# A change to a kernel

A Trainium2 kernel in raw Bass. Each change is traced through the code before it is run; then its result is given, and at the end why.

## The inputs

From the reference program:

~~~python
kernel_name = 'mk_decoder_postln_d2_seqx_r8_0c5b99'
~~~

The reference program's inputs, by name, type and shape:

~~~text
x: float32 [32, 64, 128]
ctx_1024: float32 [32, 64, 128]
L0_attn_Wq: float32 [128, 128]
L0_attn_Wk: float32 [128, 128]
L0_attn_Wv: float32 [128, 128]
L0_attn_Wo: float32 [128, 128]
L0_xattn_Wq: float32 [128, 128]
L0_xattn_Wk: float32 [128, 128]
L0_xattn_Wv: float32 [128, 128]
L0_xattn_Wp: float32 [128, 128]
L0_xattn_bp: float32 [128]
L0_xattn_ln_g: float32 [8]
L0_xattn_ln_b: float32 [8]
L0_ffn_w_gate: float32 [352, 128]
L0_ffn_w_up: float32 [352, 128]
L0_ffn_w_down: float32 [128, 352]
L1_attn_cpe1_w: float32 [128, 1, 3]
L1_attn_cpe1_b: float32 [128]
L1_attn_norm1_g: float32 [128]
L1_attn_norm1_b: float32 [128]
L1_attn_in_w: float32 [128, 128]
L1_attn_in_b: float32 [128]
L1_attn_actp_w: float32 [128, 128]
L1_attn_actp_b: float32 [128]
L1_attn_dwc_w: float32 [128, 1, 3]
L1_attn_dwc_b: float32 [128]
L1_attn_qk_w: float32 [128, 256]
L1_attn_qk_b: float32 [256]
L1_attn_lepe_w: float32 [128, 1, 3]
L1_attn_lepe_b: float32 [128]
L1_attn_out_w: float32 [128, 128]
L1_attn_out_b: float32 [128]
L1_attn_cpe2_w: float32 [128, 1, 3]
L1_attn_cpe2_b: float32 [128]
L1_attn_norm2_g: float32 [128]
L1_attn_norm2_b: float32 [128]
L1_attn_fc1_w: float32 [128, 512]
L1_attn_fc1_b: float32 [512]
L1_attn_fc2_w: float32 [512, 128]
L1_attn_fc2_b: float32 [128]
L1_xattn_Wq: float32 [128, 128]
L1_xattn_bq: float32 [128]
L1_xattn_Wk: float32 [128, 128]
L1_xattn_bk: float32 [128]
L1_xattn_Wv: float32 [128, 128]
L1_xattn_bv: float32 [128]
L1_xattn_Wo: float32 [128, 128]
L1_xattn_bo: float32 [128]
L1_ffn_W_router: float32 [128, 8]
L1_ffn_W_gate: float32 [8, 128, 256]
L1_ffn_b_gate: float32 [8, 256]
L1_ffn_W_up: float32 [8, 128, 256]
L1_ffn_b_up: float32 [8, 256]
L1_ffn_W_out: float32 [8, 256, 128]
L1_ffn_b_out: float32 [8, 128]
~~~

## The kernel

This version passes the check below. Parts that the changes do not touch are left out, as marked.

~~~python
from contextlib import ExitStack
import numpy as np
import concourse.bass as bass
from concourse import mybir
F32 = mybir.dt.float32
BF16 = mybir.dt.bfloat16
I32 = mybir.dt.int32
U32 = mybir.dt.uint32
ALU = mybir.AluOpType
ACT = mybir.ActivationFunctionType
AX = mybir.AxisListType.X
B, S, D = 32, 64, 128
H, DK = 16, 8
P = 128
TILES = 4
TOK = TILES * P
SEQ = TOK // S
XBANK = -(-SEQ * 128 // 512)
CHUNKS = B * S // TOK
# ... lines 20 to 22 left out
PAIRS = H // 2
EPS = 1e-5
# ... lines 25 to 28 left out
ABOVE_TIE = float(np.float32(1.0 - 2.0 ** -23))
MAGIC = 1.5 * 2.0 ** 22
COLS = ["x_ln_g", "x_ln_b", "cpe1_b", "n1_g", "n1_b", "in_b", "actp_b", "dwc_b", "q_b", "k_b", "lepe_b",
        "out_b", "cpe2_b", "n2_g", "n2_b", "fc2_b", "bq", "bk", "bv",
        "cpe1_w0", "cpe1_w1", "cpe1_w2", "dwc_w0", "dwc_w1", "dwc_w2", "lepe_w0", "lepe_w1", "lepe_w2",
        "cpe2_w0", "cpe2_w1", "cpe2_w2"]
COL = {n: k for k, n in enumerate(COLS)}
# ... lines 36 to 42 stand in the diff
    TAB[_n] = (_w, _w + _c)
# ... lines 44 to 50 stand in the diff
BLOCK_PE = steps("n_turned 1", "n_back 1", "in_proj 1", "act_proj 1", "lk_proj 1", "lq_proj 1", "v_turned 1",
                 "roped 1", "roped 2", "kv_sum 1", "l_den 1", "l_num 1", "att_turned 1", "out_proj 1",
                 "n_turned 2", "n_back 2", "fc1_done 1", "fc1_done 2", "fc1_done 3", "fc1_done 4", "fc2_done 1")
BLOCK_ACT = steps("conv_mid 1", "n_here 1", "y_here 1", "conv_mid 2", "act_here 1", "xi_here 1",
# ... lines 55 to 61 left out
ORDER = {
# ... lines 63 to 68 left out
    "act": (
        1, 1, 2, 2, 2, 1, 1, 2, 2, 1, 1, 1, 1, 1, 1, 1, 2, 1, 4, 2, 2, 1, 1, 2, 1, 4, 2, 1, 2, 2, 3, 3, 2,
        2, 3, 2, 2, 1, 1, 1, 3, 2, 1, 1, 1, 1, 2, 1, 1, 2, 1, 5, 1, 2, 4, 1, 1, 1, 2, 1, 1, 2, 1, 1, 1, 3,
        1, 1, 6, 1, 2, 1, 1, 1, 1, 6, 1, 1, 1, 1, 3, 1, 1, 1, 2, 6, 2, 1, 1, 1, 1, 1, 1, 1, 1, 1, 1, 1, 1,
        1, 4, 1, 1, 1, 2, 1, 1, 1, 1, 5, 2, 1, 3, 2, 2, 2, 1, 1, 2, 3, 1, 1, 1, 1, 1, 1, 1, 1, 1, 1, 1, 1,
        1, 1, 1, 1, 1, 1, 1, 3,),
    "dve": (
        1, 1, 4, 4, 2, 2, 2, 2, 4, 2, 4, 1, 2, 1, 7, 4, 3, 1, 4, 1, 1, 1, 3, 1, 1, 1, 5, 1, 2, 1, 4, 1, 3,
        1, 3, 1, 1, 17, 1, 1, 2, 10, 2, 1, 13, 3, 1, 14, 2, 2, 4, 2, 4, 1, 3, 1, 1, 2, 7, 4, 1, 2, 1, 2,
        10, 1, 1, 1, 2, 2, 4, 1, 1, 2, 5, 1, 3, 1, 3, 2, 2, 21, 3, 1, 1, 1, 1, 1, 1, 1, 1, 1, 1, 1, 4, 1,
        1, 1, 13, 1, 2, 1, 1, 1, 1, 1, 3, 1, 2, 1, 1, 1, 1, 1, 1, 1, 1, 1, 1, 1, 1, 1, 3, 1, 1, 1, 1, 2,
        1, 1, 1, 1, 1, 1, 3, 1, 2, 6, 1, 1, 1, 1, 1, 1, 2, 2, 1, 6, 2, 3, 1, 4, 1, 1, 1, 6, 1, 12, 2, 3,
        6, 2, 6, 2, 2, 1, 1, 1, 1, 2, 2, 2, 1, 11, 18, 6, 1, 12, 2, 3, 2, 2, 4, 2, 4, 1, 2, 1, 9, 4, 1, 2,
        1, 2, 5, 1, 3, 1, 3, 5, 3, 2, 2, 2, 4, 3, 2, 2, 1, 1, 1, 2, 1, 1, 3, 3, 2, 1, 1, 5, 1, 5, 1, 1, 1,
        2, 1, 4, 2, 1, 1, 2, 2, 1, 1, 2, 2, 1, 1, 2, 2, 1, 1, 2, 2, 1, 1, 2, 6, 1, 1, 1, 5, 1, 1, 13,),
    "pool": (
        1, 1, 4, 1, 2, 2, 2, 1, 1, 5, 4, 2, 4, 6, 6, 2, 2, 2, 2, 6, 2, 2, 9, 9, 4, 2, 4, 6, 8, 8,),
}
def spans_of(numbers):
    spans = []
    for n in sorted(numbers):
        if spans and spans[-1].stop == n:
            spans[-1] = range(spans[-1].start, n + 1)
# ... lines 92 to 94 left out
def weave(first, second, order):
    turns = (first, second)
    for k, count in enumerate(order):
        for _ in range(count):
# ... lines 99 to 101 left out
def at_once(program):
    for _ in program:
# ... lines 104 to 106 left out
def decoder(nc, x_in, ctx_in, mats_in, cols_in, fp4_gu_in, fp4_d_in, fc1_in, fc1b_in, fc2_in, bp_in, bo_in,
            router_in, wg_in, wu_in, eb_in, wo_in, bout_in, tables_in, cmask_in, identb_in, out):
    with ExitStack() as ctx:
        def sb(name, shape, dt=F32):
            return ctx.enter_context(nc.sbuf_tensor(name, shape, dt))
        def sem(name):
            return ctx.enter_context(nc.semaphore(name))
        cleared = []
        def placed(t, at, *shape):
            size = int(np.prod(shape))
            letters = "abc"[:len(t.shape) - 1]
            flat = t[(slice(None),) * len(t.shape)].rearrange(f"p {' '.join(letters)} -> p ({' '.join(letters)})")
            assert at + size <= flat.shape[1]
            names = "uvw"[:len(shape)]
            return flat[:, at:at + size].rearrange(f"p ({' '.join(names)}) -> p {' '.join(names)}",
                                                   **dict(zip(names, shape)))
        def signal(name):
            s = sem(name)
            cleared.append(s)
            return s
# ... lines 127 to 129 left out
        cmask = sb("cmask", [P, S], BF16)
# ... lines 131 to 147 left out
        ps = ctx.enter_context(nc.psum_tensor("ps", [P, 8, 512], F32))
        def stream(k):
            name = f"s{k}_"
            h = Stream()
            h.ps = ps[:, 4 * k:4 * k + 4, :]
            h.xin = sb(name + "xin", [P, TILES, P])
# ... lines 154 to 161 left out
            h.k4 = sb(name + "k4", [P, SEQ, GH, S])
            h.v2_all = sb(name + "v2", [P, SEQ * H + WINDOW - 2, DK + 1])
            h.v2 = h.v2_all[:, 0:SEQ * H, :].rearrange("p (b h) e -> p b h e", h=H)
            h.probs = sb(name + "probs", [P, 2, H, S])
            h.pT = sb(name + "pT", [P, 2, PAIRS, P])
            h.row_max = sb(name + "row_max", [P, 2, H])
            h.rden = sb(name + "rden", [P, 2, H])
# ... lines 169 to 173 left out
            h.rs = sb(name + "rs", [P, 2])
            h.t_cos = placed(h.pT, 0, TOK)
            h.t_sin = placed(h.pT, TOK, TOK)
# ... lines 177 to 183 stand in the diff
            h.qe = placed(work, QW, QW)
            h.xq = placed(work, 2 * QW, TILES, P)
            h.sg = placed(h.k4, 0, 2, FFN)
            h.hT = placed(h.k4, 2 * FFN, 2, FFN_PAD)
            h.hq = sb(name + "hq", [P, 2, FFN_PAD])
            h.a0, h.a1, h.xn, h.y0, h.y1, h.xi, h.lep = (placed(work, k * TOK, TOK) for k in range(7))
            h.e_q, h.e_k, h.q_rope = (placed(h.k4, k * TOK, TOK) for k in range(3))
            h.nt = placed(h.k4, 3 * TOK, TILES, P)
            h.l_q, h.l_k, h.act_res = h.qT, h.kT, placed(h.resid, 0, TOK)
            h.kvd = placed(h.pT, 0, SEQ, P)
            h.k_rope = placed(h.pT, 2 * TOK, TILES, P)
            h.att = placed(h.pT, 3 * TOK, TILES, P)
            h.gel = placed(h.probs, 0, HID // P, TOK)
# ... lines 197 to 201 left out
            h.kmd = sb(name + "kmd", [P, SEQ, H])
            h.zden = sb(name + "zden", [P, TILES * H])
# ... lines 204 to 210 left out
            h.esg = placed(h.k4, 0, 2, TOK)
            h.acc = placed(h.k4, 2 * TOK, TILES, P)
            h.ewT = placed(h.k4, 3 * TOK, TOK)[0:EXPERTS, :]
            h.ehid = placed(h.pT, 0, 2, 2, TOK)
# ... lines 215 to 223 left out
            h.q_proj = signal(name + "q_proj")
            h.k_proj = signal(name + "k_proj")
# ... lines 226 to 242 left out
            h.projected = signal(name + "projected")
            h.ct_turned = signal(name + "ct_turned")
            h.ct_here = signal(name + "ct_here")
# ... lines 246 to 251 stand in the diff
            h.gated = signal(name + "gated")
            h.silu_here = signal(name + "silu_here")
            h.hidden = signal(name + "hidden")
# ... lines 255 to 274 left out
            h.x_here = sem(name + "x_here")
            h.c_here = sem(name + "c_here")
# ... lines 277 to 279 left out
        fp4_gu = placed(streams[1].k4, 0, 2 * KC, P)
        fp4_d = placed(streams[1].k4, 2 * KC * P, FFN_PAD)
        def col(name):
            return cols[:, COL[name]:COL[name] + 1]
        def mat(name):
            return mats[:, MAT[name], :]
        def tab(name):
            a, b = TAB[name]
            return tabs[:, a:b]
        def seqs(t):
            return t.rearrange("p (b n) -> p b n", n=S)
        def tile(t):
            return slice(P * t, P * t + P)
        ident = tab("ident")
        mats_here = sem("mats_here")
        tabs_here = sem("tabs_here")
        mask_here = sem("mask_here")
        fp4_here = sem("fp4_here")
        late_here = sem("late_here")
        last_stored = sem("last_stored")
        zeros_set = sem("zeros_set")
        v_ones_set = sem("v_ones_set")
        conv_mids_set = sem("conv_mids_set")
        v_zeros_set = sem("v_zeros_set")
        consts_set = sem("consts_set")
        once = sem("once")
# ... lines 306 to 311 stand in the diff
        spans = spans_of([s.num for s in cleared])
        block = ctx.enter_context(nc.Block())
        @block.sync
        def _(sp):
            def tiles(dram, c, k):
                return dram.rearrange("(c k t p) d -> c k p t d", k=STREAMS, t=TILES, p=P)[c, k]
            def load(c, k):
                sp.dma_start(streams[k].cin[:, :, :], tiles(ctx_in, c, k)).then_inc(streams[k].c_here, 16)
                sp.dma_start(streams[k].xin[:, :, :], tiles(x_in, c, k)).then_inc(streams[k].x_here, 16)
            def prefetch(c):
                for k, h in enumerate(streams):
# ... lines 323 to 341 left out
            sp.dma_start(mats[:, :, :], mats_in).then_inc(mats_here, 16)
# ... lines 343 to 348 left out
            for dst, src in late:
                sp.dma_start(dst, src).then_inc(late_here, 16)
# ... lines 351 to 353 left out
            with sp.Fori(0, PASSES - 1) as c:
                prefetch(c + 1)
                close_pass()
                for k, h in enumerate(streams):
                    sp.dma_start(tiles(out, c, k), h.x[:, :, :]).then_inc(h.stored, 16)
                open_pass()
            for k, h in enumerate(streams):
# ... lines 361 to 365 left out
        def _(pe):
            def turn_x(h, sub, src, bank):
                yield
                for t in range(TILES):
                    if sub:
                        pe.wait_ge(h.x_new, (sub - 1) * TILES + t + 1)
                    ins = pe.transpose(h.ps[:, bank, tile(t)], src[:, t, :], ident)
                ins.then_inc(h.xt_turned, 1)
            def values(h, src, w, bank):
                for b in range(SEQ):
                    for half in range(2):
                        ins = pe.matmul(h.ps[S * half:S * half + S, bank + b // 4, tile(b % 4)],
                                        src[:, S * b:S * b + S], mat(w), start=True, stop=True)
                ins.then_inc(h.v_proj, 1)
            def attention_tiles(h, n, sub, causal, w_out, tail={}):
                base = n * TILES
                def turn_probs(t, part):
                    yield
                    pe.wait_ge(h.exped, base + t + 1)
                    if n or t or part:
                        pe.wait_ge(h.pT_here, 2 * (base + t) + part)
                    for j in range(4):
                        ins = pe.transpose(h.ps[:, 2, tile(j)],
                                           h.probs[:, t % 2, 8 * part + 2 * j:8 * part + 2 * j + 2, :]
                                           .rearrange("p h k -> p (h k)"), ident)
                    ins.then_inc(h.p_turned, 1)
                def score(t, part):
                    bank = part
                    if causal:
                        pe.matmul(h.ps[:, bank, :].rearrange("p (h k) -> p h k", k=S), identb[:, :],
                                  cmask[:, :].rearrange("p (o k) -> p o k", o=1).to_broadcast([P, 8, S]),
                                  start=True, stop=False, skip_group_check=True)
                    for g in (2 * part, 2 * part + 1):
                        for b in range(2):
                            sq = 2 * t + b
                            ins = pe.matmul(h.ps[S * b:S * b + S, bank, 256 * (g % 2):256 * (g % 2) + 256],
                                            h.q4[:, g, S * sq:S * sq + S],
# ... lines 403 to 405 left out
                for u in range(TILES + 5):
                    if 0 <= u - 4 < TILES:
# ... lines 408 to 411 left out
                        pe.matmul(h.ps[:, 3, P:2 * P], h.headsT[:, u % 2, :], mat(w_out),
# ... lines 413 to 424 left out
                    if 0 <= u - 3 < TILES:
# ... lines 426 to 429 left out
                        pe.transpose(h.ps[:, 3, 0:P], h.heads[:, (u - 3) % 2, :], ident).then_inc(h.heads_turned, 1)
# ... lines 431 to 460 left out
            def turn_heads(h, j):
                yield
                pe.wait_ge(h.hln, HEADS_NORM * (2 - j))
# ... lines 464 to 467 left out
            def self_attention(h):
# ... lines 469 to 476 left out
                pe.wait_ge(mats_here, 16)
# ... lines 478 to 480 left out
                pe.matmul(h.ps[:, 1, 0:TOK], mat("a0_qs"), h.xT[:, :], start=True, stop=True).then_inc(h.q_proj, 1)
                pe.matmul(h.ps[:, 2, 0:TOK], mat("a0_k"), h.xT[:, :], start=True, stop=True)
                pe.matmul(h.ps[:, 3, 0:TOK], mat("a0_ks"), h.xT[:, :], start=True, stop=True).then_inc(h.k_proj, 1)
# ... lines 484 to 499 left out
                yield from attention_tiles(h, 1, 1, False, "a1_o")
# ... lines 501 to 546 left out
            def linear_block(h):
# ... lines 548 to 554 left out
                pe.matmul(h.ps[:, 3, 0:TOK], mat("in"), h.xn[:, :], start=True, stop=True).then_inc(h.block_pe, 1)
                pe.matmul(h.ps[:, 0, 0:TOK], mat("actp"), h.xn[:, :], start=True, stop=True).then_inc(h.block_pe, 1)
                yield
                pe.wait_ge(h.block_act, BLOCK_ACT["xi_here 1"])
                pe.matmul(h.ps[:, 1, 0:TOK], mat("k"), h.xi[:, :], start=True, stop=True).then_inc(h.block_pe, 1)
                pe.matmul(h.ps[:, 2, 0:TOK], mat("q"), h.xi[:, :], start=True, stop=True).then_inc(h.block_pe, 1)
# ... lines 561 to 564 left out
                    ins = pe.matmul(h.ps[:, 0, tile(t)], h.l_k[:, tile(t)], tab("rope"), start=True, stop=True)
# ... lines 566 to 568 left out
                pe.matmul(h.ps[:, 1, 0:TOK], tab("rope"), h.l_q[:, :], start=True, stop=True).then_inc(h.block_pe, 1)
# ... lines 570 to 591 left out
                for t in range(TILES):
                    ins = pe.transpose(h.ps[:, 2, tile(t)], h.att[:, t, :], ident)
# ... lines 594 to 596 left out
                pe.matmul(h.ps[:, 3, 0:TOK], mat("out"), h.y0[:, :], start=True, stop=True).then_inc(h.block_pe, 1)
                pe.matmul(h.ps[:, 1, 0:TOK], mat("a2_k"), h.cT[:, :], start=True, stop=True).then_inc(h.k_proj, 1)
# ... lines 599 to 630 left out
                for t in range(TILES):
                    ins = pe.transpose(h.ps[:, 1, tile(t)], h.y1[:, tile(t)], ident)
                ins.then_inc(h.projected, TILES)
            def causal_cross_attention(h):
# ... lines 635 to 637 left out
                pe.matmul(h.ps[:, 0, 0:TOK], mat("a2_q"), h.xT[:, :], start=True, stop=True).then_inc(h.q_proj, 1)
                yield from attention_tiles(h, 2, 4, True, "a2_o")
            def experts(h):
# ... lines 641 to 657 left out
                for n in range(2 * EXPERTS):
# ... lines 659 to 661 left out
                    for k, w in enumerate((wg, wu)):
# ... lines 663 to 665 left out
                    if n == 1:
                        yield
                        pe.wait_ge(h.ew_here, 1)
                        for t in range(TILES):
                            ins = pe.transpose(h.ps[0:EXPERTS, 3, tile(t)], h.ew[:, t, :], ident)
# ... lines 671 to 689 left out
            for c in range(2 * KC):
                pe.transpose(ps[:, c // 4, tile(c % 4)], fp4_gu[:, c, :], ident)
            for c in range(KC):
# ... lines 693 to 698 stand in the diff
                pe.wait_ge(opened["pe"], 1)
                pe.sem_clear(opened["pe"])
                weave(network(streams[0]), network(streams[1]), ORDER["pe"])
                pe.drain().then_inc(through["pe"], 1)
        @block.scalar
        def _(act):
            def take_x(h, n, bank):
                yield
                act.wait_ge(h.xt_turned, n)
                act.activation(h.xT[:, :], h.ps[:, bank, 0:TOK], ACT.Copy).then_inc(h.xt_here, 1)
            def take_values(h, n, bank):
# ... lines 710 to 712 left out
                for half in range(2):
                    rows = slice(S * half, S * half + S)
                    for q in range(XBANK):
                        ins = act.activation(
                            h.v2[rows, 4 * q:4 * q + 4, half::2, 0:DK],
                            h.ps[rows, bank + q, :].rearrange("p (b j s d) -> p b j s d", b=4, s=2, d=DK)[:, :, :, half, :],
                            ACT.Copy)
                ins.then_inc(h.v2_here, 1)
            def spread_queries(h, n):
# ... lines 722 to 724 left out
                for g in range(GROUPS):
                    rows = slice(32 * g, 32 * g + 32)
                    ins = act.activation(h.q4[rows, g, :], h.qT[rows, :], ACT.Copy)
                ins.then_inc(h.q4_here, 1)
            def spread_keys(h, n):
                yield
                act.wait_ge(h.k_here, n + 1)
                for m in range(GH):
                    ins = act.activation(h.k4[:, :, m, :], seqs(h.kT[:, :]), ACT.Copy, scale=tab("member")[:, m:m + 1])
# ... lines 734 to 741 stand in the diff
                act.activation(dst[:, :], h.ps[:, j, 0:TOK], ACT.Identity, scale=col("x_ln_g"), bias=col("x_ln_b")).then_inc(sig, 1)
            def attention_tiles(h, n, bias=None, tail={}):
                base = n * TILES
                def take_probs(t, part):
                    yield
                    act.wait_ge(h.p_turned, 2 * (base + t) + part + 1)
                    if t >= 2:
                        act.wait_ge(h.mixed, base + t - 1)
                    act.activation(h.pT[:, t % 2, 4 * part:4 * part + 4, :].rearrange("p j q -> p (j q)"), h.ps[:, 2, :],
                                   ACT.Copy).then_inc(h.pT_here, 1)
                for u in range(TILES + 5):
                    if 0 <= u - 1 < TILES:
                        yield from take_probs(u - 1, 0)
                    if 0 <= u - 3 < TILES:
                        t = u - 3
                        yield
                        act.wait_ge(h.heads_turned, base + t + 1)
                        if bias is None:
                            ins = act.activation(h.headsT[:, t % 2, :], h.ps[:, 3, 0:P], ACT.Copy)
                        else:
                            ins = act.activation(h.headsT[:, t % 2, :], h.ps[:, 3, 0:P], ACT.Identity, bias=bias)
                        ins.then_inc(h.headsT_here, 1)
                    if 0 <= u - 1 < TILES:
                        yield from take_probs(u - 1, 1)
                    if u < TILES:
                        yield
                        act.wait_ge(h.shifted, base + u + 1)
                        act.activation(h.probs[:, u % 2, :, :], h.probs[:, u % 2, :, :], ACT.Exp).then_inc(h.exped, 1)
                    if u - TILES in tail:
                        yield from tail[u - TILES](h)
            def self_attention(h):
                yield
                act.wait_ge(h.ct_turned, 1)
                act.activation(h.cT[:, :], h.ps[:, 0, 0:TOK], ACT.Copy).then_inc(h.ct_here, 1)
# ... lines 776 to 779 left out
                yield from attention_tiles(h, 0, None, {2: lambda h: square_heads(h, 1)})
                yield from gain_heads(h, 1, h.kT, h.k_here)
                yield from spread_keys(h, 1)
            def cross_attention(h):
# ... lines 784 to 788 left out
                yield from attention_tiles(h, 1)
            def ffn(h):
                yield from take_x(h, 3, 3)
                for u in range(TILES + 3):
# ... lines 793 to 798 left out
                    if 0 <= u - 1 < TILES:
# ... lines 800 to 804 left out
                        act.activation(h.hT[:, t % 2, :], h.ps[:, 2, 0:FFN_PAD], ACT.Copy).then_inc(h.hT_here, 1)
            def linear_block(h):
# ... lines 807 to 809 left out
                act.activation(h.a0[:, :], h.ps[:, 0, 0:TOK], ACT.Identity, scale=cw1[:, 0:1], bias=col("cpe1_b")).then_inc(h.block_act, 1)
                act.activation(h.xT[:, :], h.ps[:, 0, 0:TOK], ACT.Copy).then_inc(h.xt_here, 1)
                yield
                act.wait_ge(h.block_pe, BLOCK_PE["n_back 1"])
                act.activation(h.xn[:, :], h.ps[:, 2, 0:TOK], ACT.Identity, scale=col("n1_g"), bias=col("n1_b")).then_inc(h.block_act, 1)
# ... lines 815 to 819 left out
                act.activation(h.y1[:, :], h.y0[:, :], ACT.Identity, scale=col("dwc_w1"), bias=col("dwc_b")).then_inc(h.block_act, 1)
# ... lines 821 to 833 left out
                for half in range(2):
                    rows = slice(S * half, S * half + S)
                    ins = act.activation(h.vz[rows, :, half, :], h.ps[rows, 3, 0:TOK].rearrange("p (t e) -> p t e", e=P), ACT.Copy)
# ... lines 837 to 839 left out
                act.activation(h.lep[:, :], h.xi[:, :], ACT.Identity, scale=col("lepe_w1"), bias=col("lepe_b")).then_inc(h.block_act, 1)
                yield
                act.wait_ge(h.block_pe, BLOCK_PE["roped 1"])
                act.activation(h.k_rope[:, :, :].rearrange("p t e -> p (t e)"), h.ps[:, 0, 0:TOK], ACT.Copy).then_inc(h.block_act, 1)
                yield
                act.wait_ge(h.block_pe, BLOCK_PE["roped 2"])
                act.activation(h.q_rope[:, :], h.ps[:, 1, 0:TOK], ACT.Copy).then_inc(h.block_act, 1)
                yield
                act.wait_ge(h.block_dve, BLOCK_DVE["x2_here 1"])
                act.activation(h.a0[:, :], h.a1[:, :], ACT.Identity, scale=cw1[:, 1:2], bias=col("cpe2_b")).then_inc(h.block_act, 1)
# ... lines 850 to 852 left out
                act.activation(h.xn[:, :], h.ps[:, 1, 0:TOK], ACT.Identity, scale=col("n2_g"), bias=col("n2_b")).then_inc(h.block_act, 1)
# ... lines 854 to 858 left out
            def causal_cross_attention(h):
                yield from take_x(h, 5, 3)
                yield from spread_queries(h, 2)
                yield from attention_tiles(h, 2, col("bv"))
            def experts(h):
# ... lines 864 to 867 left out
                for n in range(2 * EXPERTS):
# ... lines 869 to 873 left out
                    if n == 1:
                        yield
                        act.wait_ge(h.ew_turned, 1)
                        act.activation(h.ewT[:, :], h.ps[0:EXPERTS, 3, 0:TOK], ACT.Copy).then_inc(h.ewT_here, 1)
# ... lines 878 to 884 left out
            act.wait_ge(tabs_here, 48)
            act.wait_ge(fp4_w_turned, 1)
            act.activation(gu_w[:, 0:4 * P], ps[:, 0, :], ACT.Copy)
# ... lines 888 to 893 stand in the diff
                act.sem_clear(opened["act"])
                weave(network(streams[0]), network(streams[1]), ORDER["act"])
                act.drain().then_inc(through["act"], 1)
        @block.vector
        def _(dve):
            def quantize(h, src, dst, blocks, sig, count):
# ... lines 900 to 903 left out
                def over(t):
                    return t.rearrange("p (b o) -> p b o", o=1).to_broadcast([P, blocks, BLOCK])
                dve.tensor_reduce(m, src, AX, ALU.max, apply_absolute_value=True).then_inc(sig, 1)
                yield
                dve.wait_ge(sig, count + 1)
                dve.tensor_scalar(m, m, 1.0 / 6.0, 1e-12, ALU.mult, ALU.max).then_inc(sig, 1)
# ... lines 910 to 914 left out
                dve.scalar_tensor_tensor(v3, src, ABOVE_TIE, over(rc), ALU.mult, ALU.mult).then_inc(sig, 1)
# ... lines 916 to 920 left out
                dve.tensor_scalar(e, e, 1.0, MAGIC, ALU.max, ALU.mult).then_inc(sig, 1)
                yield
                dve.wait_ge(sig, count + 6)
                dve.tensor_tensor(v, v, e, ALU.add).then_inc(sig, 1)
                yield
                dve.wait_ge(sig, count + 7)
                dve.tensor_tensor(v, v, e, ALU.subtract).then_inc(sig, 1)
                yield
                dve.wait_ge(sig, count + 8)
                return dve.tensor_tensor(dst, v3, over(m), ALU.mult)
            def sum_norm(h, sub, t, y, res):
# ... lines 932 to 935 left out
                dve.tensor_tensor(h.r[:, t % 2, :], y, res, ALU.add).then_inc(h.summed, 1)
# ... lines 937 to 942 left out
            def norm_x(h, sub, t, src=None):
                yield
                dve.wait_ge(h.rstd_here, sub * TILES + t + 1)
                dve.tensor_scalar(h.x[:, t, :], h.r[:, t % 2, :] if src is None else src,
                                  h.mv[:, t % 2, 0:1], h.rs[:, t % 2:t % 2 + 1], ALU.subtract, ALU.mult).then_inc(h.x_new, 1)
            def attention_tiles(h, n, sub, res, tail={}):
                base = n * TILES
                for u in range(TILES + 5):
                    if 0 <= u - 4 < TILES:
                        yield
                        dve.wait_ge(h.projected, sub * TILES + u - 3)
                        if u == 4 and res is h.resid:
                            dve.wait_ge(h.resid_here, 1 if sub == 1 else 2)
                        yield from sum_norm(h, sub, u - 4, h.ps[:, 3, P:2 * P], res[:, u - 4, :])
                    if 0 <= u - 5:
                        yield from norm_x(h, sub, u - 5)
                    if u < TILES:
                        t = u
                        yield
                        dve.wait_ge(h.scores, base + t + 1)
                        s3 = h.ps[:, 0:2, :].rearrange("p b (h k) -> p (b h) k", k=S)
                        dve.tensor_reduce(h.row_max[:, t % 2, :], s3, AX, ALU.max).then_inc(h.max_here, 1)
                        yield
                        dve.wait_ge(h.max_here, base + t + 1)
                        if t >= 2:
                            dve.wait_ge(h.p_turned, 2 * (base + t - 2) + 2)
                        dve.tensor_tensor(
                            h.probs[:, t % 2, :, :], s3,
                            h.row_max[:, t % 2, :].rearrange("p (h o) -> p h o", o=1).to_broadcast([P, H, S]),
                            ALU.subtract).then_inc(h.shifted, 1)
                    if 0 <= u - 2 < TILES:
                        t = u - 2
                        yield
                        dve.wait_ge(h.mixed, base + t + 1)
                        m3 = h.ps[:, 3, 0:H * (DK + 1)].rearrange("p (h e) -> p h e", e=DK + 1)
                        inv = h.rden[:, t % 2, :].rearrange("p (h o) -> p h o", o=1)
                        dve.reciprocal(inv, m3[:, :, DK:DK + 1]).then_inc(h.den_here, 1)
                        yield
                        dve.wait_ge(h.den_here, base + t + 1)
                        dve.tensor_tensor(h.heads[:, t % 2, :].rearrange("p (h d) -> p h d", d=DK), m3[:, :, 0:DK],
                                          inv.to_broadcast([P, H, DK]), ALU.mult).then_inc(h.heads_here, 1)
                    if u - TILES in tail:
                        yield from tail[u - TILES](h)
            def rotated(h, j, sig, dst, here, bank, which):
# ... lines 987 to 990 left out
                for k, (d, table) in enumerate(((h.t_cos, "cos_"), (h.t_sin, "sin_"))):
                    dve.tensor_tensor(seqs(d[:, :]), seqs(h.ps[:, bank + k, 0:TOK]),
                                      tab(table + which).rearrange("p (o n) -> p o n", o=1).to_broadcast([P, SEQ, S]),
                                      ALU.mult).then_inc(h.rot, 1)
                yield
                dve.wait_ge(h.rot, 2 * j + 2)
                dve.tensor_tensor(dst[:, :], h.t_cos[:, :], h.t_sin[:, :], ALU.add).then_inc(here, 1)
            def self_attention(h):
# ... lines 999 to 1060 stand in the diff
                if half:
                    yield
                    dve.wait_ge(h.ffn_x, 1)
                yield
# ... lines 1065 to 1069 left out
            def ffn(h):
                yield
                yield from quantize_x(h, 1)
                for u in range(TILES + 3):
# ... lines 1074 to 1079 left out
                    if u < TILES:
# ... lines 1081 to 1085 left out
                        dve.tensor_tensor(h.hq[:, t % 2, 0:FFN], h.sg[:, t % 2, :], h.ps[:, 1, 0:FFN], ALU.mult).then_inc(h.hidden, 1)
# ... lines 1087 to 1104 left out
            def taps(h, n, dst, src, w):
                yield
                dve.wait_ge(h.block_act, BLOCK_ACT[f"conv_mid {n + 1}"])
                dve.scalar_tensor_tensor(seqs(dst)[:, :, 1:S], seqs(src)[:, :, 0:S - 1], col(w + "_w0"),
                                         seqs(dst)[:, :, 1:S], ALU.mult, ALU.add).then_inc(h.block_dve, 1)
                yield
                dve.wait_ge(h.block_dve, BLOCK_DVE[f"conv_left {n + 1}"])
                dve.scalar_tensor_tensor(seqs(dst)[:, :, 0:S - 1], seqs(src)[:, :, 1:S], col(w + "_w2"),
                                         seqs(dst)[:, :, 0:S - 1], ALU.mult, ALU.add).then_inc(h.block_dve, 1)
            def norm_tokens(h, n, bank):
# ... lines 1115 to 1127 left out
                for t in range(TILES):
                    ins = dve.tensor_scalar(h.nt[:, t, :], h.ps[:, bank, tile(t)], h.nmv[:, t, 0:1], h.nrs[:, t:t + 1],
                                            ALU.subtract, ALU.mult)
                ins.then_inc(h.block_dve, 1)
            def linear_block(h):
# ... lines 1133 to 1139 left out
                dve.scalar_tensor_tensor(h.l_k[:, :], h.e_k[:, :], 1.0, h.l_k[:, :], ALU.min, ALU.add).then_inc(h.block_dve, 1)
                yield
                dve.wait_ge(h.block_act, BLOCK_ACT["elu_parts 2"])
                dve.scalar_tensor_tensor(h.l_q[:, :], h.e_q[:, :], 1.0, h.l_q[:, :], ALU.min, ALU.add).then_inc(h.block_dve, 1)
                yield
                dve.wait_ge(h.block_dve, BLOCK_DVE["lqk_here 1"])
                dve.tensor_reduce(h.ksum[:, :], seqs(h.l_k[:, :]), AX, ALU.add).then_inc(h.block_dve, 1)
                yield
                dve.wait_ge(h.block_dve, BLOCK_DVE["ksum_here 1"])
                dve.scalar_tensor_tensor(
                    h.kmd[:, :, :], h.ksum[:, :].rearrange("p (b o) -> p b o", o=1).to_broadcast([P, SEQ, H]), 1.0 / S,
                    tab("head").rearrange("p (o h) -> p o h", o=1).to_broadcast([P, SEQ, H]), ALU.mult, ALU.mult
# ... lines 1152 to 1155 left out
                dve.scalar_tensor_tensor(
                    h.kvd[:, :, :], h.ps[:, 2:2 + XBANK, :].rearrange("p c (b e) -> p (c b) e", e=P), 1.0 / S,
                    tab("diag").rearrange("p (o e) -> p o e", o=1).to_broadcast([P, SEQ, P]), ALU.mult, ALU.mult
# ... lines 1159 to 1161 left out
                dve.tensor_scalar(h.zden[:, :], h.ps[:, 0, 0:TILES * H], 1e-6, None, ALU.add).then_inc(h.block_dve, 1)
# ... lines 1163 to 1175 left out
                dve.tensor_tensor(h.lep[:, :], h.ps[:, 2, 0:TOK], h.lep[:, :], ALU.add).then_inc(h.block_dve, 1)
# ... lines 1177 to 1179 left out
                dve.tensor_tensor(h.y0[:, :], h.lep[:, :], h.act_res[:, :], ALU.mult).then_inc(h.block_dve, 1)
                yield
                dve.wait_ge(h.block_pe, BLOCK_PE["out_proj 1"])
                dve.scalar_tensor_tensor(h.a1[:, :], h.ps[:, 3, 0:TOK], col("out_b"), h.a0[:, :], ALU.add, ALU.add).then_inc(h.block_dve, 1)
                yield
                dve.wait_ge(h.k_proj, 3)
                dve.tensor_scalar(h.kT[:, :], h.ps[:, 1, 0:TOK], col("bk"), None, ALU.add).then_inc(h.k_here, 1)
# ... lines 1187 to 1190 left out
                dve.scalar_tensor_tensor(h.y1[:, :], h.ps[:, 0, 0:TOK], col("fc2_b"), h.a0[:, :], ALU.add, ALU.add).then_inc(h.block_dve, 1)
# ... lines 1192 to 1198 left out
            def causal_cross_attention(h):
                yield
                dve.wait_ge(h.q_proj, 3)
                dve.tensor_scalar(h.qT[:, :], h.ps[:, 0, 0:TOK], col("bq"), float(DK) ** -0.5, ALU.add, ALU.mult).then_inc(h.q_here, 1)
                yield from attention_tiles(h, 2, 4, h.resid)
            def experts(h):
# ... lines 1205 to 1210 left out
                def over(t):
                    return t.to_broadcast([P, TILES, EXPERTS])
# ... lines 1213 to 1232 left out
                def shares():
# ... lines 1234 to 1236 left out
                    yield from step(dve.scalar_tensor_tensor(h.small[:, :, 2:3], h.top[:, :, 0:1], 1e-8, h.top[:, :, 1:2], ALU.add, ALU.add))
                    yield from step(dve.reciprocal(flat(2), flat(2)))
                    for t in range(TILES):
                        for k, w in enumerate((h.ew, h.ew2)):
                            dve.tensor_scalar(w[:, t, :], tab("iota"), h.topf[:, t, k:k + 1], h.top[:, t, k:k + 1], ALU.is_equal,
                                              ALU.mult).then_inc(h.rt, 1)
# ... lines 1243 to 1245 left out
                    yield from step(dve.tensor_tensor(h.ew[:, :, :], h.ew[:, :, :], h.ew2[:, :, :], ALU.add))
                    dve.tensor_tensor(h.ew[:, :, :], h.ew[:, :, :], over(h.small[:, :, 2:3]), ALU.mult).then_inc(h.ew_here, 1)
                    yield
                    dve.wait_ge(h.ew_here, 1)
                def add_expert(e):
                    yield
                    dve.wait_ge(h.e_out, e + 1)
                    for t in range(TILES):
                        dve.wait_ge(h.e_acc, TILES * e + t + 1)
                        dve.scalar_tensor_tensor(h.acc[:, t, :], h.ps[:, 2, tile(t)], h.ew[:, t, e:e + 1], h.acc[:, t, :],
                                                 ALU.mult, ALU.add).then_inc(h.e_acc, 1)
                for n in range(2 * EXPERTS):
# ... lines 1258 to 1261 left out
                    dve.scalar_tensor_tensor(h.ehid[:, (n // 2) % 2, n % 2, :], h.ps[:, 1, 0:TOK], eb[:, 1, n:n + 1],
                                             h.esg[:, n % 2, :], ALU.add, ALU.mult).then_inc(h.e_hid, 1)
# ... lines 1264 to 1267 left out
                    if n == 2:
                        yield
                        dve.wait_ge(h.bias_mix, 1)
                        for t in range(TILES):
                            dve.tensor_tensor(h.acc[:, t, :], h.ps[:, 3, tile(t)], h.x[:, t, :], ALU.add).then_inc(h.e_acc, 1)
# ... lines 1273 to 1298 left out
            for h in streams:
                dve.memset(h.v2[0:S, :, 0::2, DK:DK + 1], 1.0)
                ins = dve.memset(h.v2[S:P, :, 1::2, DK:DK + 1], 1.0)
            ins.then_inc(v_ones_set, 1)
            dve.wait_ge(tabs_here, 48)
            dve.tensor_scalar(cw1[:, 0:1], col("cpe1_w1"), 1.0, None, ALU.add)
            dve.tensor_scalar(cw1[:, 1:2], col("cpe2_w1"), 1.0, None, ALU.add).then_inc(conv_mids_set, 1)
# ... lines 1306 to 1314 left out
        def _(pool):
            def rstd(h, sub, t):
# ... lines 1317 to 1319 left out
                pool.tensor_tensor(h.rs[:, t % 2:t % 2 + 1], h.mv[:, t % 2, 1:2], eps[:, 0:1], ALU.add).then_inc(h.eps_added, 1)
# ... lines 1321 to 1324 left out
            def block_rstd(h, n):
                yield
                pool.wait_ge(h.block_dve, BLOCK_DVE[f"n_mean {n + 1}"])
                pool.tensor_tensor(h.nrs[:, :].rearrange("p (t o) -> p t o", o=1), h.nmv[:, :, 1:2],
                                   eps[:, :].rearrange("p (t o) -> p t o", o=1), ALU.add).then_inc(h.block_pool, 1)
# ... lines 1330 to 1335 stand in the diff
                    pool.wait_ge(h.x_new, (sub - 1) * TILES + t + 1)
                pool.tensor_tensor(h.resid[:, :, :], h.x[:, :, :],
                                   bias[:, :].rearrange("p (o d) -> p o d", o=1).to_broadcast([P, TILES, P]),
                                   ALU.add).then_inc(h.resid_here, 1)
            def norms(h, sub):
                for t in range(TILES):
# ... lines 1342 to 1347 stand in the diff
                yield from block_rstd(h, 0)
                yield from block_rstd(h, 1)
                yield from norms(h, 3)
# ... lines 1351 to 1354 left out
            pool.memset(eps[:, :], EPS).then_inc(consts_set, 1)
# ... lines 1356 to 1365 left out
def _tables():
    c = np.arange(P)
    t = {"ident": np.eye(P)}
    theta = 1.0 / 10000.0 ** (np.arange(P // 2) / (P // 2))
    rope = np.zeros((P, P))
    k = np.arange(P // 2)
    rope[2 * k, 2 * k], rope[2 * k + 1, 2 * k] = np.cos(theta), -np.sin(theta)
# ... lines 1373 to 1378 stand in the diff
    t["cos_q"], t["sin_q"] = t["cos_k"] / np.sqrt(DK), t["sin_k"] / np.sqrt(DK)
    t["head"] = c[:, None] // DK == np.arange(H)[None, :]
    t["member"] = c[:, None] // DK % GH == np.arange(GH)[None, :]
    t["iota"] = np.broadcast_to(np.arange(EXPERTS), (P, EXPERTS))
    q = c % S
    causal = np.where(np.arange(S)[None, :] <= q[:, None], 0.0, -1e30)
    return np.concatenate([t[n].astype(np.float32) for n, _ in TABLES], axis=1), causal, np.eye(P)
def kernel(**inputs):
    import concourse.bacc as bacc
    from concourse.bass_utils import run_bass_kernel_spmd
    a = {k: np.asarray(v) for k, v in inputs.items()}
    l0, l1 = "L0_attn_", "L1_attn_"
# ... lines 1391 to 1397 stand in the diff
    col = {"x_ln_g": np.tile(a["L0_xattn_ln_g"], H), "x_ln_b": np.tile(a["L0_xattn_ln_b"], H),
           "n1_g": a[l1 + "norm1_g"], "n1_b": a[l1 + "norm1_b"], "n2_g": a[l1 + "norm2_g"], "n2_b": a[l1 + "norm2_b"],
           "q_b": a[l1 + "qk_b"][0:P], "k_b": a[l1 + "qk_b"][P:],
# ... lines 1401 to 1412 left out
    halves = lambda b: b.reshape(EXPERTS * 2, P).T
    arrays = {
        "x": a["x"].reshape(B * S, D), "ctx": a["ctx_1024"].reshape(B * S, D),
# ... lines 1416 to 1418 left out
        "fc1": a[l1 + "fc1_w"], "fc1b": a[l1 + "fc1_b"].reshape(HID // P, P).T, "fc2": rows(a[l1 + "fc2_w"], HID // P),
# ... lines 1420 to 1431 left out
    out = nc.dram_tensor("out_x", (B * S, D), F32, kind="ExternalOutput").ap()
    decoder(nc, *aps, out)
    got = run_bass_kernel_spmd(nc, [feed], core_ids=[0])
    return got.results[0]["out_x"].reshape(B, S, D)
~~~

## The check

Each version is built for the chip and then run in the instruction-level simulator with its race detector on. The run must end, and the outputs must be finite and agree with the reference within bounds. A version can fail by a data race, a semaphore race, a deadlock, NaN or inf, wrong values, a read of memory that it has not written, or a refusal by the build. The simulator fills memory that was never written with NaN and refuses most reads of bytes that still belong to an earlier tile. The race detector takes semaphore waits and drains, with what follows from them, as order. Queue order serves between TensorE's matmuls and transposes, except in the row-tile case below; on another engine it does not order a compute instruction's write after an earlier compute instruction's read, whatever the distance. It also counts as data races, when nothing orders them, two engines on one PSUM bank and 32-partition quadrant, reads included; two matmuls from different row tiles of one tiling mode into one bank and quadrant; and two Pool instructions in which different Q7 cores both read or both write the same 16 partitions, the cores being counted from each operand's start partition. A wait on an engine's compute instruction covers its earlier compute instructions. Most reads of SBUF or PSUM bytes last written under another tensor's name are refused, padding included.

## Change 1, to the kernel above

~~~diff
--- before.py
+++ after.py
@@ -36,7 +36,8 @@
 MATS = ["a0_q", "a0_qs", "a0_k", "a0_ks", "a0_v", "a0_o", "a1_q", "a1_k", "a1_v", "a1_o",
         "in", "actp", "q", "k", "out", "a2_q", "a2_k", "a2_v", "a2_o"]
 MAT = {n: k for k, n in enumerate(MATS)}
-TABLES = [("ident", P), ("rope", P), ("diag", P), ("cos_q", S), ("sin_q", S), ("cos_k", S), ("sin_k", S),
+CENTRED = ["a1_q", "a1_k"]
+TABLES = [("ident", P), ("rope", P), ("diag", P), ("centre", P), ("cos_q", S), ("sin_q", S), ("cos_k", S), ("sin_k", S),
           ("head", H), ("member", GH), ("iota", EXPERTS)]
 TAB, _w = {}, 0
 for _n, _c in TABLES:
@@ -44,7 +45,7 @@
     _w += _c
 TABLE_W = _w
 WINDOW = 12
-HEADS_NORM = 17
+HEADS_NORM, RSQRT = 5, 12
 LATE = 11
 def steps(*names):
     return {n: k + 1 for k, n in enumerate(names)}
@@ -177,7 +178,7 @@
             h.qk = [placed(h.probs, 2 * (1 - j) * TOK, TILES * H, DK) for j in range(2)]
             h.qk2 = [placed(h.probs, 2 * (1 - j) * TOK + TOK, TILES * H, DK) for j in range(2)]
             work = sb(name + "work", [P, 7 * TOK])
-            h.qks, h.qkv, h.qky, h.qkt = (placed(work, k * TILES * H, TILES * H) for k in range(4))
+            h.qkv, h.qky, h.qkt = (placed(work, k * TILES * H, TILES * H) for k in range(3))
             h.qmax = sb(name + "qmax", [P, QW // BLOCK])
             h.qrcp = sb(name + "qrcp", [P, QW // BLOCK])
             h.qv = placed(work, 0, QW)
@@ -246,6 +247,7 @@
             h.rot = signal(name + "rot")
             h.hln = signal(name + "hln")
             h.squared = signal(name + "squared")
+            h.rsqrt = signal(name + "rsqrt")
             h.qk_turned = signal(name + "qk_turned")
             h.fq = signal(name + "fq")
             h.ffn_x = signal(name + "ffn_x")
@@ -306,6 +308,8 @@
         fp4_w_ready = sem("fp4_w_ready")
         fp4_w_turned = sem("fp4_w_turned")
         fp4_w_here = sem("fp4_w_here")
+        centred = sem("centred")
+        centred_here = sem("centred_here")
         ENGINES = ("pe", "act", "dve", "pool")
         through = {e: signal("through_" + e) for e in ENGINES}
         opened = {e: sem("opened_" + e) for e in ENGINES}
@@ -693,6 +697,11 @@
                 ins = pe.transpose(ps[:, 2, tile(c)], fp4_d[:, tile(c)], ident)
             ins.then_inc(fp4_w_turned, 1)
             pe.wait_ge(fp4_w_here, 1)
+            pe.wait_ge(mats_here, 16)
+            for k, w in enumerate(CENTRED):
+                ins = pe.matmul(ps[:, 4, tile(k)], mat(w), tab("centre"), start=True, stop=True)
+            ins.then_inc(centred, 1)
+            pe.wait_ge(centred_here, 1)
             pe.wait_ge(mask_here, 16)
             pe.wait_ge(late_here, 16 * LATE)
             with pe.Fori(0, PASSES):
@@ -734,8 +743,8 @@
                 ins.then_inc(h.k4_here, 1)
             def square_heads(h, j):
                 yield
-                act.wait_ge(h.hln, HEADS_NORM * (1 - j) + 3)
-                act.activation(h.qk2[j], h.qk[j], ACT.Square).then_inc(h.squared, 1)
+                act.wait_ge(h.k_proj if j else h.q_proj, 2)
+                act.activation(h.qk2[j], h.ps[:, j, 0:TOK].rearrange("p (h d) -> p h d", d=DK), ACT.Square).then_inc(h.squared, 1)
             def gain_heads(h, j, dst, sig):
                 yield
                 act.wait_ge(h.qk_turned, 2 - j)
@@ -888,6 +897,10 @@
             act.activation(gu_w[:, 4 * P:6 * P], ps[:, 1, 0:2 * P], ACT.Copy)
             act.activation(d_w[:, :, :], ps[:, 2, 0:KC * P].rearrange("p (c n) -> p c n", n=P),
                            ACT.Copy).then_inc(fp4_w_here, 1)
+            act.wait_ge(centred, 1)
+            for k, w in enumerate(CENTRED):
+                ins = act.activation(mat(w), ps[:, 4, tile(k)], ACT.Copy)
+            ins.then_inc(centred_here, 1)
             act.wait_ge(late_here, 16 * LATE)
             with act.Fori(0, PASSES):
                 act.wait_ge(opened["act"], 1)
@@ -999,62 +1012,44 @@
                 yield from rotated(h, 0, h.q_proj, h.qT, h.q_here, 0, "q")
                 yield from rotated(h, 1, h.k_proj, h.kT, h.k_here, 2, "k")
                 dve.wait_ge(h.stored, 16)
-                centre, invert, scale = heads_norm(h, 1)
-                yield from attention_tiles(h, 0, 0, h.xin, {1: centre, 2: invert, 3: scale})
+                sum_squares, scale = heads_norm(h, 1)
+                yield from attention_tiles(h, 0, 0, h.xin, {1: lambda h: gone(3), 2: lambda h: both(sum_squares(h), gone(6)), 3: lambda h: gone(3), 4: scale})
+            def gone(n):
+                for _ in range(n): yield "gone"
+            def both(a, b):
+                yield from a
+                yield from b
             def heads_norm(h, j):
                 c = HEADS_NORM * (1 - j)
                 G = TILES * H
                 src = h.ps[:, j, 0:TOK].rearrange("p (h d) -> p h d", d=DK)
-                def over(t):
-                    return t.rearrange("p (h o) -> p h o", o=1).to_broadcast([P, G, DK])
-                def newton(c):
-                    yield
-                    dve.wait_ge(h.hln, c)
-                    dve.tensor_tensor(h.qkt, h.qky, h.qky, ALU.mult).then_inc(h.hln, 1)
-                    yield
-                    dve.wait_ge(h.hln, c + 1)
-                    dve.scalar_tensor_tensor(h.qkt, h.qkt, -0.5, h.qkv, ALU.mult, ALU.mult).then_inc(h.hln, 1)
-                    yield
-                    dve.wait_ge(h.hln, c + 2)
-                    dve.scalar_tensor_tensor(h.qky, h.qkt, 1.5, h.qky, ALU.add, ALU.mult).then_inc(h.hln, 1)
-                def centre(h):
-                    yield
-                    if j:
-                        dve.wait_ge(h.k_proj, 2)
-                    else:
-                        dve.wait_ge(h.q_proj, 2)
-                    dve.tensor_reduce(h.qks, src, AX, ALU.add).then_inc(h.hln, 1)
-                    yield
-                    dve.wait_ge(h.hln, c + 1)
-                    dve.tensor_scalar(h.qks, h.qks, 1.0 / DK, None, ALU.mult).then_inc(h.hln, 1)
-                    yield
-                    dve.wait_ge(h.hln, c + 2)
-                    dve.tensor_tensor(h.qk[j], src, over(h.qks), ALU.subtract).then_inc(h.hln, 1)
-                def invert(h):
+                def sum_squares(h):
                     yield
                     dve.wait_ge(h.squared, 2 - j)
                     dve.tensor_reduce(h.qkv, h.qk2[j], AX, ALU.add).then_inc(h.hln, 1)
                     yield
-                    dve.wait_ge(h.hln, c + 4)
-                    dve.tensor_scalar(h.qkv, h.qkv, 1.0 / DK, EPS, ALU.mult, ALU.add).then_inc(h.hln, 1)
-                    yield
-                    dve.wait_ge(h.hln, c + 5)
+                    dve.wait_ge(h.hln, c + 1)
+                    dve.tensor_scalar(h.qkv, h.qkv, DK * EPS, None, ALU.add).then_inc(h.hln, 1)
+                    yield
+                    dve.wait_ge(h.hln, c + 2)
                     dve.tensor_scalar(h.qkt.bitcast(I32), h.qkv.bitcast(I32), 1, None, ALU.logical_shift_right).then_inc(h.hln, 1)
                     yield
-                    dve.wait_ge(h.hln, c + 6)
+                    dve.wait_ge(h.hln, c + 3)
                     dve.tensor_scalar(h.qky.bitcast(I32), h.qkt.bitcast(I32), -1.0, float(0x5F3759DF),
                                       ALU.mult, ALU.add).then_inc(h.hln, 1)
-                    yield from newton(c + 7)
-                    yield from newton(c + 10)
                 def scale(h):
-                    yield from newton(c + 13)
-                    yield
-                    dve.wait_ge(h.hln, c + 16)
-                    dve.tensor_tensor(h.qk[j], h.qk[j], over(h.qky), ALU.mult).then_inc(h.hln, 1)
-                return centre, invert, scale
+                    yield
+                    dve.wait_ge(h.rsqrt, RSQRT * (2 - j))
+                    dve.scalar_tensor_tensor(h.qk[j], src, float(DK) ** 0.5, h.qky.rearrange("p (h o) -> p h o", o=1)
+                                             .to_broadcast([P, G, DK]), ALU.mult, ALU.mult).then_inc(h.hln, 1)
+                return sum_squares, scale
             def cross_attention(h):
-                for part in heads_norm(h, 0):
-                    yield from part(h)
+                sum_squares, scale = heads_norm(h, 0)
+                yield from gone(3)
+                yield from sum_squares(h)
+                yield from gone(6)
+                yield from gone(3)
+                yield from scale(h)
                 yield from attention_tiles(h, 1, 1, h.resid, {2: lambda h: quantize_x(h, 0)})
             def quantize_x(h, half):
                 tiles = slice(TILES // 2 * half, TILES // 2 * (half + 1))
@@ -1330,6 +1325,24 @@
                 yield
                 pool.wait_ge(h.block_pool, BLOCK_POOL[f"n_eps {n + 1}"])
                 pool.tensor_tensor(h.nrs[:, :], h.nrs[:, :], minus_half[:, :], ALU.pow).then_inc(h.block_pool, 1)
+            def rsqrt_heads(h, j):
+                c = RSQRT * (1 - j)
+                for k in range(3):
+                    yield
+                    if k == 0:
+                        pool.wait_ge(h.hln, HEADS_NORM * (1 - j) + 4)
+                    else:
+                        pool.wait_ge(h.rsqrt, c + 4 * k)
+                    pool.tensor_tensor(h.qkt, h.qky, h.qky, ALU.mult).then_inc(h.rsqrt, 1)
+                    yield
+                    pool.wait_ge(h.rsqrt, c + 4 * k + 1)
+                    pool.tensor_tensor(h.qkt, h.qkt, h.qkv, ALU.mult).then_inc(h.rsqrt, 1)
+                    yield
+                    pool.wait_ge(h.rsqrt, c + 4 * k + 2)
+                    pool.tensor_scalar(h.qkt, h.qkt, -0.5, 1.5, ALU.mult, ALU.add).then_inc(h.rsqrt, 1)
+                    yield
+                    pool.wait_ge(h.rsqrt, c + 4 * k + 3)
+                    pool.tensor_tensor(h.qky, h.qkt, h.qky, ALU.mult).then_inc(h.rsqrt, 1)
             def residual(h, sub, bias):
                 yield
                 for t in range(TILES):
@@ -1342,6 +1355,8 @@
                     yield from rstd(h, sub, t)
             def network(h):
                 yield from norms(h, 0)
+                yield from rsqrt_heads(h, 1)
+                yield from rsqrt_heads(h, 0)
                 yield from residual(h, 1, bp)
                 yield from norms(h, 1)
                 yield from norms(h, 2)
@@ -1373,6 +1388,7 @@
     rope[2 * k, 2 * k + 1], rope[2 * k + 1, 2 * k + 1] = np.sin(theta), np.cos(theta)
     t["rope"] = rope
     t["diag"] = c[:, None] // DK == c[None, :] // DK
+    t["centre"] = t["ident"] - t["diag"] / DK
     angle = np.arange(S)[None, :] * (10000.0 ** (-(c % DK // 2) * (2.0 / DK)))[:, None]
     sign = np.where(c % 2 == 0, -1.0, 1.0)[:, None]
     t["cos_k"], t["sin_k"] = np.cos(angle), sign * np.sin(angle)
@@ -1391,7 +1407,7 @@
     swap = np.arange(P) ^ 1
     mats = {"a0_q": a[l0 + "Wq"].T, "a0_qs": a[l0 + "Wq"][swap].T, "a0_k": a[l0 + "Wk"].T, "a0_ks": a[l0 + "Wk"][swap].T,
             "a0_v": a[l0 + "Wv"].T, "a0_o": a[l0 + "Wo"].T,
-            "a1_q": a["L0_xattn_Wq"].T, "a1_k": a["L0_xattn_Wk"].T, "a1_v": a["L0_xattn_Wv"].T, "a1_o": a["L0_xattn_Wp"].T,
+            "a1_q": a["L0_xattn_Wq"], "a1_k": a["L0_xattn_Wk"], "a1_v": a["L0_xattn_Wv"].T, "a1_o": a["L0_xattn_Wp"].T,
             "in": a[l1 + "in_w"], "actp": a[l1 + "actp_w"], "q": a[l1 + "qk_w"][:, 0:P], "k": a[l1 + "qk_w"][:, P:],
             "out": a[l1 + "out_w"],
             "a2_q": a["L1_xattn_Wq"].T, "a2_k": a["L1_xattn_Wk"].T, "a2_v": a["L1_xattn_Wv"].T, "a2_o": a["L1_xattn_Wo"].T}
~~~

### Trace

1. Hunks in order.
   - `MATS`/`TABLES`: new `CENTRED` list and a "centre" table of 128 columns.
   - `HEADS_NORM` goes from 17 to 5; `RSQRT = 12` is new.
   - `h.qks` is dropped; `qkv, qky, qkt` become the first three slices of `work`.
   - New cleared signal `h.rsqrt`; new one-shot semaphores `centred` and `centred_here`.
   - PE prologue: two matmuls into PSUM bank 4. ACT prologue: two copies back into `mats`.
   - `square_heads` reads PSUM bank `j` and waits on the projection.
   - DVE `heads_norm` becomes `sum_squares` (4 turns) and `scale` (1 turn), with `gone` turns as padding.
   - Pool gains `rsqrt_heads` (12 turns), called for j=1 and j=0 between `norms(h, 0)` and `residual(h, 1, bp)`.
   - Host: centre matrix added; the two weights are passed untransposed.
   - `ORDER` is not touched.

2. Weight centring. `pe.matmul(ps[:, 4, tile(k)], mat(w), tab("centre"))` gives W.T @ C, where W is stored [out, in] and C = I - diag/8. The result is [in, out], centred per head over the output columns, which is the old W.T layout with the mean removed. `t["diag"] / DK` is a boolean array divided to floats, so the host line is sound.

3. Prologue order. PE waits `mats_here` 16 before reading `mats`. Its earlier transposes already use `ident` from the same `tabs` tensor. ACT waits `centred` 1, which sits on the second matmul and covers the first, so the overwrite of `mats` follows both reads. PE then waits `centred_here` 1 before the loop. Bank 4 has one writer followed by one reader. Both matmuls start with `start=True` on disjoint columns and nothing accumulates across them, so the second one's clearing of the bank's bits does no harm, because the Trainium skill's PSUM page says bits are cleared, not data.

4. Arithmetic. `qkv` = sum of squares + 8·EPS, y ≈ rsqrt(qkv), result = src·sqrt(8)·y = src / sqrt(mean square + EPS). The Pool step computes t = y·y, t·v, 1.5 - 0.5t, then y·t, three times. This agrees with the removed Newton form.

5. Semaphore totals. `hln`: j=1 gives 4 + 1 = 5, and j=0 starts at c = 5 and ends at 10. Pool waits `HEADS_NORM * (1 - j) + 4`, that is 4 and then 9. `rsqrt`: 12 after j=1, 24 after j=0; `scale` waits `RSQRT * (2 - j)`, also 12 and 24. The values fit. Operands are SBUF fp32 on Pool, with PSUM left to ACT and DVE, so they are legal.

6. DVE turn count. The old head norm took 3 + 10 + 4 = 17 turns. New self-attention tails take 3 + (4 + 6) + 3 + 1 = 17; new cross takes 3 + 4 + 6 + 3 + 1 = 17. `ORDER["dve"]` therefore still lines up.

7. Pool turn count. `ORDER["pool"]` gives the first stream 1+4+2+2+1+4+4+6+2+2+2+9+4+4+8 = 55 turns, and the second also 55. A stream with 54 yields needs 55 turns: six norms of 8, two block norms of 2 and two residuals of 1 fit that, though some of those lines are left out. The new program adds 24 yields per stream, and the table was not changed. Does the shifted interleaving still agree with DVE's?

8. Pool groups per stream are now: 1-8 `norms 0`, 9-20 `rsqrt_heads(1)`, 21-32 `rsqrt_heads(0)`, 33 residual. After n turns, n-1 groups are emitted, since each program opens with a yield. The table, A for stream 0 and B for stream 1, emits up to: A4 B1 A6 B3 A8 B4 A9 B9 A13 B11 A17 B17 A23 B19 A25 B21 A27 B27 A29 B29 A38. Thus Pool A21, waiting s0 `hln` 9, is queued ahead of Pool B20, the last increment of s1 `rsqrt` to 12. Pool B21, waiting s1 `hln` 9, is queued ahead of Pool A32, which brings s0 `rsqrt` to 24.

9. DVE groups, counting two turns per `rotated` and, per tile of summing and statistics, three for the first two tiles and four for the last two (part of those lines is left out): self `sum_squares` 36-39, self `scale` 55, cross `sum_squares` 59-62, cross `scale` 72. `ORDER["dve"]` emits up to: … A51 B25 A54 B26 A55 B43 A56 B44 A58 B54 A60 B55 A73 B58 A74 B72.

10. First cycle. DVE B55 (`scale`, s1 `rsqrt` 12) is emitted within B55, after A60 and before A62. It needs Pool B20, which is behind Pool A21. Pool A21 needs DVE A62, because the fourth increment of cross `sum_squares` makes `hln` 9. DVE A62 is behind DVE B55. ScalarE/VectorE/GpSimdE queues are strict FIFO in the skill, so a blocked head stops the rest and the cycle closes.

11. Is the cycle an artefact of one miscounted turn? The second pair tests that. DVE A72 (s0 `rsqrt` 24) is emitted in A73 while B stands at 55. It needs Pool A32, behind Pool B21, which needs DVE B62. DVE B62 comes only within B72, after A72. With four turns for every tile, `scale` becomes A74 and `sum_squares` B61-64; A74 is still emitted when B stands at 58, so this second cycle survives.

12. What does `weave` do with the 24 turns per stream beyond the table? Those lines are left out. Draining them at the end does not alter the order in step 8, since every group named there lies within the printed counts. A strict check of leftovers would instead refuse the build, but no printed line shows one.

13. Weighing. Weights, prologue ordering, arithmetic and semaphore totals hold. The fault is that Pool's untouched turn table now places one stream's reciprocal-root steps ahead of the other's, against the order in which DVE needs them. It is fixed in the instruction streams, so it is met on every schedule, in the first pass. The forecast is a deadlock between Pool and DVE.

Verdict before the run: it deadlocks (chance of passing: 7 in 100).

### Result

The version deadlocked.

~~~text
DeadlockException: Deadlock detected!
simulate(): machine quiescent with 43 timeline(s) still parked — deadlock:
  core 0 I-2228: parked on SemWait { wait: SyncWait { sync_type: semaphore, id: 135, ant_name: Some("s0_qk_turned"), wait_mode: sem_ge_imm, wait_value: Some(1), wait_reg: None }, receive_overhead_ns: 8 }
  core 0 I-2902: parked on SemWait { wait: SyncWait { sync_type: semaphore, id: 134, ant_name: Some("s0_rsqrt"), wait_mode: sem_ge_imm, wait_value: Some(12), wait_reg: None }, receive_overhead_ns: 7 }
[cut]
~~~

## Trying a fix

Steps 7, 8 and 13 found it: `ORDER["pool"]` is stale. `s0_rsqrt` 12 is DVE A55, behind which `s0_qk_turned` 1 waits. Pool A20 sits behind Pool B9, which needs DVE B39, after A55. The message is cut. The table must place all 24 new turns in DVE's order.

~~~diff
--- before.py
+++ after.py
@@ -84,5 +84,5 @@
         2, 1, 4, 2, 1, 1, 2, 2, 1, 1, 2, 2, 1, 1, 2, 2, 1, 1, 2, 2, 1, 1, 2, 6, 1, 1, 1, 5, 1, 1, 13,),
     "pool": (
-        1, 1, 4, 1, 2, 2, 2, 1, 1, 5, 4, 2, 4, 6, 6, 2, 2, 2, 2, 6, 2, 2, 9, 9, 4, 2, 4, 6, 8, 8,),
+        1, 1, 4, 1, 2, 2, 14, 17, 13, 13, 4, 2, 4, 6, 6, 2, 2, 2, 2, 6, 2, 2, 9, 9, 4, 2, 4, 6, 8, 8,),
 }
 def spans_of(numbers):
~~~

Pool now emits A6 B3 A20 B20 A33 B33 A37 B35, then the old order. A20 precedes every need beyond DVE A55; B20 needs about B47, A33 needs A62 and B33 needs B62, in DVE's order. Both streams total 79 turns. `residual` moves later, but its reader comes after `scale`. The remaining risk is in left-out PE lines: `scale` now reads bank `j` late, so a hidden write there could race. Chance of passing: 84 in 100.

The patched version passed the check.

The run confirms that the recounted Pool entries cure the fault: the same check passes, though the patched version was not run on a chip. They give up some freedom: `s1`'s B4 to B8 now follow A20. The try's "`residual` moves later" holds only against the kernel before change 1, where it was group A9, ahead of B5; under the stale table A33 followed B29, and now it follows B20. In the cause, "all 24 new turns" is 24 per stream, 48 in all. B20's need of "about B47" rests on left-out lines. The passing run met no race on bank `j`.

## Why change 1 failed

The rule is the Trainium skill's strict FIFO queues: a blocked Pool or DVE head holds back all behind it, so a chip would hang too. By the same count Pool likely stops even before B9, at B5, whose statistics DVE emits in B34 (partly left-out lines). Before the change Pool's table also put B5 to B9 ahead of A10, but DVE waited on no `h.rsqrt` there, so no cycle closed.

The trace in hindsight. The forecast was right, and the stale Pool table in steps 8 and 13 is the real cause, but the cycle named is not the one met. Step 10's "First cycle" follows from its counts but is not the first: its DVE head, B55, stands behind DVE A55, which never clears. The trace's own lists in steps 8 and 9 contained the pair that was met.

The recounted groups in steps 8 and 9 hold. Steps 7, 9 and 12 rest partly on left-out lines (`sum_norm`, Pool norms, `weave`); the first run settles step 12's doubt about a refusal, since the build accepted the leftover turns. Both of the trace's cycles are absent from the patched version: Pool B20 precedes A21, and A32 precedes B21.

To carry over. When work moves to another engine in streams interleaved by fixed turn tables, recount that engine's table too, and test every new cross-engine wait, the earliest of each stream first, against what the other stream has queued ahead of its producer.
